# A change to a kernel

A Trainium2 kernel in raw Bass. Each change is traced through the code before it is run; then its result is given, and at the end why.

## The inputs

The reference program's inputs, by name, type and shape:

~~~text
x: float32 [6250, 64]
src: int32 [206250]
dst: int32 [206250]
edge_attr_32: float32 [206250, 32]
L0_gnn_u: float32 [256, 32]
L0_gnn_W1: float32 [96, 64]
L0_gnn_b1: float32 [64]
L0_gnn_W2: float32 [160, 64]
L0_gnn_b2: float32 [64]
L1_gnn_W0: float32 [64, 64]
L1_gnn_b0: float32 [64]
L1_gnn_W1: float32 [64, 64]
L1_gnn_b1: float32 [64]
L1_gnn_W2: float32 [64, 64]
L1_gnn_b2: float32 [64]
L3_gnn_W1: float32 [64, 64]
L3_gnn_b1: float32 [64]
L3_gnn_W2: float32 [64, 64]
L3_gnn_b2: float32 [64]
L3_gnn_W3: float32 [64, 64]
L3_gnn_b3: float32 [64]
~~~

## The kernel

This version passes the check below. Parts that the changes do not touch are left out, as marked.

~~~python
from contextlib import ExitStack
import concourse.bass as bass
from concourse import mybir
P = 128
N = 6250
E = 206250
D = 64
FE = 32
FG = 32
NB = -(-N // P)
NP = NB * P
LAST = N - (NB - 1) * P
GT = 4
UN = 4
T = -(-E // (P * GT * UN)) * GT * UN
NG = T // GT
EP = P * T
PADNODE = 8191
ROW = FE + 4
C_SLO, C_DLO, C_SRC, C_DST = FE, FE + 1, FE + 2, FE + 3
CAP = P
J = NB + 1
SLOTS = NP * J
OVB = SLOTS
ROWS = SLOTS + EP
BIG = 1.0e6
PARTS = 3
ZW = PARTS * D
SG = -(-J // GT)
NS = 4
EPS = 1e-5
F32 = mybir.dt.float32
BF16 = mybir.dt.bfloat16
I32 = mybir.dt.int32
ALU = mybir.AluOpType
ACT = mybir.ActivationFunctionType
AX = mybir.AxisListType.X
class Names:
    pass
class Chain:
    def __init__(self, eng, sem, base):
        self.eng, self.sem, self.base, self.n = eng, sem, base, 0
    def __call__(self, ins, apart=False):
        self.n += 1
        ins.then_inc(self.sem, 1)
        (wait_apart if apart else wait)(self.eng, self.sem, self.base + self.n)
def looped(eng, count, unroll, body):
    for n in range(min(unroll, count)):
        body(n, n)
    rounds = count // unroll
    if rounds > 2:
        with eng.Fori(1, rounds) as i:
            for q in range(unroll):
                body(i * unroll + q, q)
    else:
        for n in range(unroll, rounds * unroll):
            body(n, n % unroll)
    for n in range(max(rounds, 1) * unroll, count):
        body(n, n % unroll)
def wait(eng, sem, value):
    if isinstance(value, int) and value <= 0:
        return
    eng.wait_ge(sem, value)
def wait_apart(eng, sem, value):
    if isinstance(value, int):
        return wait(eng, sem, value)
    value = eng.to_reg(value)
    eng.wait_ge(sem, 1)
    eng.wait_ge(sem, value)
def build(nc, t):
    with ExitStack() as ctx:
        k = Names()
        k.inp = t
        def sb(name, shape, dt=F32):
            return ctx.enter_context(nc.sbuf_tensor(name, shape, dt))
        k.sem = lambda name: ctx.enter_context(nc.semaphore(name))
        k.bank = [ctx.enter_context(nc.psum_tensor(f"bank{i}", [P, 512], F32)) for i in range(8)]
        k.rows_d = nc.dram_tensor("rows_d", (ROWS, ROW), F32, kind="Internal").ap()
        k.a_d = nc.dram_tensor("a_d", (NB, P, J * P), BF16, kind="Internal").ap()
        k.at_d = nc.dram_tensor("at_d", (NB, P, J * P), BF16, kind="Internal").ap()
        k.z_d = nc.dram_tensor("z_d", (NP, D), F32, kind="Internal").ap()
        k.ov_d = nc.dram_tensor("ov_d", (NP, D), F32, kind="Internal").ap()
        k.degov_d = nc.dram_tensor("degov_d", (NP, 1), F32, kind="Internal").ap()
# ... lines 84 to 96 left out
        k.iota = sb("iota", [P, P])
        k.ident = sb("ident", [P, P])
        k.identb = sb("identb", [P, P], BF16)
# ... lines 100 to 154 left out
        layers(nc, k)
def layer_norm(dve, act_sem, std_sem, count, link, k, src, dst):
    link(dve.bn_stats(k.st6[:, :], src), apart=True)
    dve.bn_aggr(k.mv[:, :], k.st6[:, :]).then_inc(act_sem, 1)
# ... lines 159 to 161 left out
    return dve.tensor_scalar(dst, dst, 0.0, None, ALU.max)
def split3(pool, link, z, rem, parts):
    link(pool.tensor_copy(parts[0], z), apart=True)
    link(pool.tensor_tensor(rem, z, parts[0], ALU.subtract), apart=True)
    link(pool.tensor_copy(parts[1], rem), apart=True)
    return pool.tensor_tensor(parts[2], rem, parts[1], ALU.subtract)
def block_of(tile, b):
    return tile[:, bass.ds(b, 1), :].rearrange("p o f -> p (o f)")
def parts_of(tile, b):
    return [tile[:, bass.ds(b, 1), i, :].rearrange("p o f -> p (o f)") for i in range(PARTS)]
def node_rows(dram):
    return dram.rearrange("(b p) f -> p b f", p=P)
def prologue(nc, k):
# ... lines 175 to 191 left out
    with nc.Block() as block:
        @block.sync
        def _(sp):
            x = k.inp["x"]
            sp.wait_ge(s["p_zero"], 1)
            sp.dma_start(k.xres[:, 0:NB - 1, :], x[0:(NB - 1) * P].rearrange("(b p) f -> p b f", p=P)
                         ).then_inc(s["p_x"], 16)
            sp.dma_start(k.xres[0:LAST, NB - 1, :], x[(NB - 1) * P:N]).then_inc(s["p_x"], 16)
            sp.dma_start(k.srci, k.inp["src"]).then_inc(s["p_idx"], 16)
            sp.dma_start(k.dsti, k.inp["dst"]).then_inc(s["p_idx"], 16)
            sp.dma_start(k.w1n[:, :], k.inp["L0_gnn_W1"][0:D]).then_inc(s["p_w"], 16)
            for j in range(GT):
                sp.dma_start(k.w1e4[FE * j:FE * (j + 1), j, :], k.inp["L0_gnn_W1"][D:D + FE]).then_inc(s["p_w"], 16)
            sp.dma_start(k.w2na[:, :], k.inp["L0_gnn_W2"][0:P]).then_inc(s["p_w"], 16)
            sp.dma_start(k.w2u[:, :], k.inp["L0_gnn_W2"][P:P + FG]).then_inc(s["p_w"], 16)
            sp.dma_start(k.u0[:, :], k.inp["u0_in"]).then_inc(s["p_w"], 16)
            for i, w in enumerate((k.inp["L1_gnn_W0"], k.inp["L1_gnn_W1"], k.inp["L1_gnn_W2"], k.inp["L3_gnn_W1"], k.inp["L3_gnn_W2"])):
                sp.dma_start(k.wl[:, i, :], w).then_inc(s["p_w"], 16)
            for i, b in enumerate((k.inp["L0_gnn_b1"], k.inp["L0_gnn_b2"], k.inp["L1_gnn_b0"], k.inp["L1_gnn_b1"], k.inp["L1_gnn_b2"],
                                   k.inp["L3_gnn_b1"], k.inp["L3_gnn_b2"], k.inp["L3_gnn_b3"])):
                sp.dma_start(k.bias[:, i, :], b.partition_broadcast(P)).then_inc(s["p_w"], 16)
            sp.dma_start(k.w3[:, :], k.inp["L3_gnn_W3"]).then_inc(s["p_w"], 16)
            sp.wait_ge(s["p_slot"], 2)
            for b in range(NB):
                sp.dma_start(k.rows_d[b * P * J:(b + 1) * P * J].rearrange("(p j) c -> p (j c)", p=P),
                             k.slotrow).then_inc(s["p_clear"], 16)
            sp.dma_start(node_rows(k.ov_d), k.ovf[:, :, :]).then_inc(s["p_clear"], 16)
            with nc.allow_non_contiguous_dma(reason="one word per node"):
                sp.dma_start(k.degov_d.rearrange("(b p) f -> p (b f)", p=P), k.degov[:, :]).then_inc(s["p_clear"], 16)
            sp.wait_ge(s["p_clear"], 16 * (NB + 2))
        @block.gpsimd
        def _(pool):
            link = Chain(pool, s["p_k"], 0)
            link(pool.iota(k.iota[:, :], [[1, P]], base=0, channel_multiplier=0, allow_small_or_imprecise_dtypes=True))
            link(pool.memset(k.ident[:, :], 0.0))
            link(pool.affine_select(out=k.ident[:, :], in_=k.ident[:, :], compare_op=ALU.not_equal, fill=1.0, base=0,
                                    pattern=[[-1, P]], channel_multiplier=1))
            pool.tensor_copy(k.identb[:, :], k.ident[:, :])
            link(pool.memset(k.notbefore[:, :], -2.0))
            link(pool.affine_select(out=k.notbefore[:, :], in_=k.notbefore[:, :], compare_op=ALU.is_ge, fill=0.0,
                                    base=0, pattern=[[1, P]], channel_multiplier=-1))
            link(pool.memset(k.negfrom[:, :], -1.0))
            link(pool.affine_select(out=k.negfrom[:, :], in_=k.negfrom[:, :], compare_op=ALU.is_ge, fill=0.0,
                                    base=0, pattern=[[-1, P]], channel_multiplier=1))
            pool.memset(k.one1[:, :], 1.0)
            pool.memset(k.onesb[:, :], 1.0).then_inc(s["p_const"], 1)
            def split(b, q):
                wait_apart(pool, s["p_z"], b + 1)
                sub = Chain(pool, s["p_split"], 4 * b)
                sub(split3(pool, sub, block_of(k.zf, b), k.rem[:, :], parts_of(k.z3a, b)))
            looped(pool, NB, 2, split)
        @block.tensor
        def _(pe):
            pe.wait_ge(s["p_const"], 1)
            pe.wait_ge(s["p_w"], 16 * WLOADS)
            pe.wait_ge(s["p_u"], 1)
            pe.matmul(cps[:, 0:D], k.u0b[:, :], k.w2u[:, :], start=True, stop=True).then_inc(s["p_c2"], 1)
            def step(b, q):
                wait_apart(pe, s["p_in"], b + 1)
                pe.transpose(tr[0:D, 0:P], k.lin_in[:, q, :], k.ident[:, :]).then_inc(s["p_tr"], 1)
                pe.wait_ge(s["p_trs"], b + 1)
                pe.matmul(mm[q][:, 0:D], k.linT[:, :], k.w1n[:, :], start=True, stop=True
                          ).then_inc(s["p_mm"], 1)
            looped(pe, NB, 2, step)
        @block.scalar
        def _(act):
            act.wait_ge(s["p_slot"], 2)
            def step(b, q):
                act.wait_ge(s["p_ln"], b + 1)
                act.activation(k.std[:, :], k.mv[:, 1:2], ACT.Sqrt, bias=k.epsc[:, :]).then_inc(s["p_std"], 1)
                act.wait_ge(s["p_tr"], b + 1)
                act.copy(k.linT[:, :], tr[0:D, 0:P]).then_inc(s["p_trs"], 1)
            looped(act, NB, 2, step)
        @block.vector
        def _(dve):
# ... lines 267 to 297 left out
            dve.wait_ge(s["p_w"], 16 * WLOADS)
            dve.tensor_copy(k.u0b[:, :], k.u0[:, 0:1].to_broadcast([FG, P])).then_inc(s["p_u"], 1)
            dve.wait_ge(s["p_c2"], 1)
            link(dve.tensor_tensor(k.c2[:, :], cps[:, 0:D], k.bias[:, 1, :], ALU.add))
# ... lines 302 to 313 left out
            def step(b, q):
                norm(b, q)
                if not (isinstance(b, int) and b == 0):
                    table(b - 1, 1 - q)
            looped(dve, NB, 2, step)
            table(NB - 1, (NB - 1) % 2)
def bucket_stage(nc, k):
# ... lines 321 to 326 left out
    LINKS = 10
    turned = k.bank[0][:, 0:256].bitcast(BF16).rearrange("p (j e) -> p j e", j=GT)
# ... lines 329 to 333 left out
    def counts(q):
        return k.bank[4 + q][:, GT * D:(GT + 1) * D]
    with nc.Block() as block:
        @block.sync
        def _(sp):
            def load(n, q):
                wait(sp, scattered[q], 16 * GT * (n // UN) if isinstance(n, int) else (n - q) * 16)
                sp.dma_start(k.rowbuf[:, q, :, :], k.inp["edge_rows"][:, bass.ds(n * GT, GT), :]).then_inc(loaded[q], 16)
            looped(sp, NG, UN, load)
            for q in range(UN):
                sp.wait_ge(scattered[q], 16 * GT * (NG // UN))
        @block.gpsimd
        def _(pool):
            limit = pool.to_reg(ROWS - 1)
            def scatter(n, q):
                wait_apart(pool, s["pos"], n + 1)
                for j in range(GT):
                    pool.indirect_dma_start(k.rows_d, bass.IndirectOffsetOnAxis(ap=k.posi[:, q, j:j + 1], axis=0),
                                            k.rowbuf[:, q, j, :], None, bounds_check=limit, oob_is_err=False
                                            ).then_inc(scattered[q], 16)
            looped(pool, NG, UN, scatter)
        @block.tensor
        def _(pe):
            def turn(n, q):
                pe.wait_ge(s["onehot"], n + 1)
                wait(pe, s["onehot_ts"], n)
                for j in range(GT):
                    ins = pe.transpose(turned[:, j, :], k.ab[:, q, j, :], k.identb[:, :])
                ins.then_inc(s["onehot_t"], 1)
            def step(n, u):
                q = u % 2
                pe.wait_ge(s["onehot_ts"], n + 1)
                for j in range(GT):
                    if j != shared - 1:
                        last = max(j + 1, shared) - GT
                        wait(pe, s["intra"], GT * n + last)
                    out = same[j]
                    pe.matmul(out, k.abT[:, q, j, :], k.abT[:, q, 0:j + 1, :].rearrange("p j e -> p (j e)"),
                              start=True, stop=False)
                    pe.matmul(out[:, j * P:(j + 1) * P], k.identb[:, :], k.notbefore[:, :], start=False, stop=True
                              ).then_inc(s["same"], 1)
                turn(n + 1, 1 - q)
                wait(pe, s["over"], n - 1)
                wait(pe, s["run"], n)
                for j in range(GT):
                    pe.matmul(picked(q)[:, j, :], k.abT[:, q, j, :], k.run[:, :], start=True, stop=True)
                for j in range(GT):
                    ins = pe.matmul(counts(q), k.ab[:, q, j, :], k.ab[:, q, j, D:2 * D],
                                    start=(j == 0), stop=(j == GT - 1))
                ins.then_inc(s["counted"], 1)
                pe.wait_ge(s["over"], n + 1)
                wait(pe, s["pos"], n)
                pe.matmul(ovbefore, k.negfrom[:, :], k.over[:, q, :], start=True, stop=True)
                pe.matmul(ovtotal, k.onesb[:, :], k.over[:, q, :], start=True, stop=True).then_inc(s["ovcount"], 1)
            turn(0, 0)
            looped(pe, NG, UN, step)
        @block.scalar
        def _(act):
            def keep(n, q):
                wait(act, s["counted"], n - 1)
                act.wait_ge(s["onehot_t"], n + 1)
                act.copy(k.abT[:, q, :, :], turned).then_inc(s["onehot_ts"], 1)
            def step(n, u):
                q = u % 2
                wait(act, s["over"], n - 1)
                for j in range(GT):
                    if j:
                        act.wait_ge(s["intra"], GT * n + j)
                    act.wait_ge(s["same"], GT * n + max(j + 1, shared))
                    act.activation(k.junk[:, 0:(j + 1) * P], same[j], ACT.Relu, bias=k.minus1[:, :],
                                   accum_out=k.intra[:, q, j:j + 1]).then_inc(s["intra"], 1)
                keep(n + 1, 1 - q)
            keep(0, 0)
            looped(act, NG, UN, step)
        @block.vector
        def _(dve):
            def onehot(n, q):
                wait(dve, s["counted"], n - 1)
                val = k.ab_val[:, bass.ds(n * 2 * GT, 2 * GT)]
                dve.tensor_tensor(k.ab[:, q, :, :].rearrange("p j (c e) -> p (j c) e", c=2),
                                  k.iota[:, 0:D].unsqueeze(1).to_broadcast([P, 2 * GT, D]),
                                  val.unsqueeze(2).to_broadcast([P, 2 * GT, D]), ALU.is_equal
                                  ).then_inc(s["onehot"], 1)
            def step(n, u):
                q = u % 2
                link = Chain(dve, s["b_c"], n * LINKS)
                tiles = bass.ds(n * GT, GT)
                onehot(n + 1, 1 - q)
                dve.wait_ge(s["counted"], n + 1)
                dve.tensor_tensor(k.run[0:D, :], counts(q)[0:D, :], k.run[0:D, :], ALU.add).then_inc(s["run"], 1)
                link(dve.tensor_tensor(k.pick[:, :, :], picked(q), k.ab[:, q, :, D:2 * D], ALU.mult))
                link(dve.tensor_reduce(k.sel[:, :], k.pick[:, :, :], AX, ALU.add))
                dve.wait_ge(s["intra"], GT * n + GT)
                link(dve.tensor_tensor(k.rank[:, :], k.sel[:, :], k.intra[:, q, :], ALU.add))
                dve.tensor_tensor(k.over[:, q, :], k.rank[:, :], k.cap[:, tiles], ALU.is_ge).then_inc(s["over"], 1)
                link(dve.scalar_tensor_tensor(k.second[:, :], k.rank[:, :], float(P), k.hop[:, tiles],
                                              ALU.is_ge, ALU.mult))
                link(dve.scalar_tensor_tensor(k.pos[:, :], k.rank[:, :], float(J), k.pos0[:, tiles],
                                              ALU.mult, ALU.add))
                link(dve.tensor_tensor(k.pos[:, :], k.pos[:, :], k.second[:, :], ALU.add))
                dve.wait_ge(loaded[u], 16 * (n // UN) + 16 if isinstance(n, int) else (n - u) * (16 // UN) + 16)
                dve.tensor_copy(k.rowbuf[:, u, :, :].bitcast(I32)[:, :, C_SLO:ROW], meta[:, tiles, :])
                dve.wait_ge(s["ovcount"], n + 1)
                link(dve.tensor_tensor_scan(k.ovseen[:, q, :], k.ones4[:, :], ovtotal, k.ovseen[:, 1 - q, GT - 1:GT],
                                            ALU.mult, ALU.add))
                link(dve.scalar_tensor_tensor(k.ovpos[:, :], ovbefore, float(OVB), k.ovseen[:, q, :],
                                              ALU.add, ALU.add))
                link(dve.tensor_tensor(k.ovpos[:, :], k.ovpos[:, :], k.pos[:, :], ALU.subtract))
                link(dve.tensor_tensor(k.ovpos[:, :], k.ovpos[:, :], k.over[:, q, :], ALU.mult))
                dve.tensor_tensor(k.posi[:, u, :], k.pos[:, :], k.ovpos[:, :], ALU.add).then_inc(s["pos"], 1)
                assert link.n == LINKS
            onehot(0, 0)
            looped(dve, NG, UN, step)
            dve.tensor_copy(k.nov[:, :], k.ovseen[:, (NG - 1) % 2, GT - 1:GT])
def edge_buffers(k):
    at = [0]
    def take(shape, dt):
        n = 1
        for d in shape:
            n *= d
        words = n if dt == F32 else n // 2
        part = k.arena[:, at[0]:at[0] + words]
        at[0] += words
        names = "abcd"[:len(shape)]
        return (part if dt == F32 else part.bitcast(dt)).rearrange(
            f"p ({' '.join(names)}) -> p {' '.join(names)}", **dict(zip(names, shape)))
    k.strip = take((2, J, ROW), F32)
    k.oh = take((SG, GT * 2, P), BF16).rearrange("p g (j e) c -> p g j e c", e=2)
    k.attr = take((2, GT * FE), F32)
    k.dT = take((2, GT, P), BF16)
    k.eT = take((2, P), F32)
    k.atile = take((SG, GT, P), BF16)
    k.attile = take((SG, GT, P), BF16)
    k.msg = take((2, GT, D), F32)
    k.msgrem = take((GT, D), F32)
    k.msg3 = take((2, GT, PARTS, D), BF16)
class Group:
    def __init__(self, b, r, g):
        self.b, self.r, self.g = b, r, g
        self.n, self.q, self.m = SG * b + g, (SG * r + g) % 2, min(GT, J - GT * g)
def edge_stage(nc, k):
    edge_buffers(k)
    strip = [k.sem(f"strip{q}") for q in range(2)]
    a_out = [k.sem(f"a_out{g}") for g in range(SG)]
    at_out = [k.sem(f"at_out{g}") for g in range(SG)]
    s = {n: k.sem(n) for n in ("lanes", "packed", "turned", "a_sum", "at_sum", "e_t", "d_t", "a_kept", "at_kept", "gathered",
                               "message", "parts", "summed", "added", "e_k", "e_c")}
    def group(b, r, g, back=0):
        if g - back < 0:
            b, r, g = b - 1, 1 - r, g + SG
        g -= back
        if isinstance(b, int) and not 0 <= b < NB:
            return None
        return Group(b, r, g)
    a_ps, at_ps, e_t = k.bank[0], k.bank[1], k.bank[3][:, 0:P]
    d_t = k.bank[2][:, 0:256].bitcast(BF16).rearrange("p (j e) -> p j e", j=GT)
    def gat(q):
        return k.bank[4 + q][:, 0:GT * D]
    def tot(q):
        return k.bank[6 + q][:, 0:GT * D].rearrange("p (j f) -> p j f", j=GT)
    def strip_loaded(b, r):
        return 16 * (b // 2) + 16 if isinstance(b, int) else (b - r) * 8 + 16
    with nc.Block() as block:
        @block.sync
        def _(sp):
            def load(b, r):
                src = k.rows_d[bass.ds(b * (P * J), P * J), :] if not isinstance(b, int) else \
                    k.rows_d[b * P * J:(b + 1) * P * J]
                sp.dma_start(k.strip[:, r, :, :], src.rearrange("(p j) c -> p j c", p=P)).then_inc(strip[r], 16)
            def step(b, r, more=True):
                for g in range(SG):
                    t = group(b, r, g)
                    sp.wait_ge(s["a_kept"], t.n + 1)
                    sp.dma_start(k.a_d[bass.ds(b, 1), :, GT * P * g:GT * P * g + t.m * P].rearrange("o p c -> p (o c)"),
                                 k.atile[:, g, 0:t.m, :].rearrange("p j c -> p (j c)")).then_inc(a_out[g], 16)
                    sp.wait_ge(s["at_kept"], t.n + 1)
                    cols = bass.ds(b * P, P)
                    own = t.m if g < SG - 1 else t.m - 1
                    sp.dma_start(k.at_d[GT * g:GT * g + own, :, cols].rearrange("a p c -> p a c"),
                                 k.attile[:, g, 0:own, :]).then_inc(at_out[g], 16)
                    if g == SG - 1:
                        sp.dma_start(k.at_d[bass.ds(b, 1), :, NB * P:J * P].rearrange("o p c -> p (o c)"),
                                     k.attile[:, g, t.m - 1, :]).then_inc(at_out[g], 16)
                if more:
                    sp.wait_ge(s["packed"], SG * b + SG)
                    sp.wait_ge(s["lanes"], SG * b + SG)
                    load(b + 2, r)
            load(0, 0)
            load(1, 1)
            looped(sp, NB - 2, 2, step)
            for b in (NB - 2, NB - 1):
                step(b, b % 2, more=False)
            for g in range(SG):
                sp.wait_ge(a_out[g], 16 * NB)
                sp.wait_ge(at_out[g], 16 * NB * (2 if g == SG - 1 else 1))
        @block.tensor
        def _(pe):
            def front(t):
                wait_apart(pe, s["lanes"], t.n + 1)
                wait(pe, s["e_t"], t.n)
                wait(pe, s["d_t"], t.n)
                pe.wait_ge(s["packed"], t.n + 1)
                pe.transpose(e_t[0:t.m * FE, :], k.attr[:, t.q, 0:t.m * FE], k.ident[:, :])
                for j in range(t.m):
                    ins = pe.transpose(d_t[:, j, :], k.oh[:, t.g, j, 1, :], k.identb[:, :])
                ins.then_inc(s["turned"], 1)
                wait(pe, s["a_kept"], t.n)
                for j in range(t.m):
                    ins = pe.matmul(a_ps[:, j * P:(j + 1) * P], k.oh[:, t.g, j, 0, :], k.oh[:, t.g, j, 1, :],
                                    start=True, stop=True)
                ins.then_inc(s["a_sum"], 1)
                wait(pe, s["at_kept"], t.n)
                for j in range(t.m):
                    ins = pe.matmul(at_ps[:, j * P:(j + 1) * P], k.oh[:, t.g, j, 1, :], k.oh[:, t.g, j, 0, :],
                                    start=True, stop=True)
                ins.then_inc(s["at_sum"], 1)
            def gather(t):
                if t is None:
                    return
                table = parts_of(k.z3a, t.b)
                pe.wait_ge(s["e_t"], t.n + 1)
                pe.wait_ge(s["d_t"], t.n + 1)
                wait(pe, s["message"], t.n - 1)
                for j in range(t.m):
                    out = gat(t.q)[:, j * D:(j + 1) * D]
                    for i in range(PARTS):
                        pe.matmul(out, k.dT[:, t.q, j, :], table[i], start=(i == 0), stop=False)
                    ins = pe.matmul(out, k.eT[:, t.q, :], k.w1e4[:, j, :], start=False, stop=True)
                ins.then_inc(s["gathered"], 1)
            def total(t):
                if t is None:
                    return
                pe.wait_ge(s["parts"], t.n + 1)
                wait(pe, s["added"], t.n - 1)
                for j in range(t.m):
                    for i in range(PARTS):
                        ins = pe.matmul(tot(t.q)[:, j, :], k.oh[:, t.g, j, 0, :], k.msg3[:, t.q, j, i, :],
                                        start=(i == 0), stop=(i == PARTS - 1))
                ins.then_inc(s["summed"], 1)
            def step(b, r):
                for g in range(SG):
                    front(group(b, r, g))
                    gather(group(b, r, g, 1))
                    total(group(b, r, g, 2))
            looped(pe, NB, 2, step)
            last = (NB - 1, (NB - 1) % 2, SG - 1)
            gather(group(*last))
            total(group(*last, 1))
            total(group(*last))
        @block.scalar
        def _(act):
            def message(t):
                if t is None:
                    return
                act.wait_ge(s["gathered"], t.n + 1)
                wait(act, s["parts"], t.n - 1)
                act.activation(k.msg[:, t.q, 0:t.m, :].rearrange("p j f -> p (j f)"), gat(t.q)[:, 0:t.m * D], ACT.Relu
                               ).then_inc(s["message"], 1)
            def step(b, r):
                for g in range(SG):
                    t = group(b, r, g)
                    act.wait_ge(s["turned"], t.n + 1)
                    wait(act, s["gathered"], t.n - 1)
                    act.copy(k.dT[:, t.q, 0:t.m, :], d_t[:, 0:t.m, :]).then_inc(s["d_t"], 1)
                    act.wait_ge(s["a_sum"], t.n + 1)
                    wait(act, a_out[g], b * 16)
                    act.copy(k.atile[:, g, 0:t.m, :].rearrange("p j c -> p (j c)"), a_ps[:, 0:t.m * P]
                             ).then_inc(s["a_kept"], 1)
                    act.wait_ge(s["at_sum"], t.n + 1)
                    wait(act, at_out[g], b * (32 if g == SG - 1 else 16))
                    act.activation(k.attile[:, g, 0:t.m, :].rearrange("p j c -> p (j c)"), at_ps[:, 0:t.m * P],
                                   ACT.Copy, accum_out=k.degp[:, g, bass.ds(b, 1)]).then_inc(s["at_kept"], 1)
                    message(group(b, r, g, 1))
            looped(act, NB, 2, step)
            message(group(NB - 1, (NB - 1) % 2, SG - 1))
        @block.gpsimd
        def _(pool):
            def pack(t):
                if t is None:
                    return
                if t.g == 0:
                    wait_apart(pool, strip[t.r], strip_loaded(t.b, t.r))
                wait_apart(pool, s["turned"], t.n - 1)
                pool.tensor_copy(k.attr[:, t.q, 0:t.m * FE].rearrange("p (j c) -> p j c", c=FE),
                                 k.strip[:, t.r, GT * t.g:GT * t.g + t.m, 0:FE]).then_inc(s["packed"], 1)
            def split(t):
                if t is None:
                    return
                link = Chain(pool, s["e_k"], 3 * t.n)
                wait_apart(pool, s["message"], t.n + 1)
                wait_apart(pool, s["summed"], t.n - 1)
                split3(pool, link, k.msg[:, t.q, 0:t.m, :], k.msgrem[:, 0:t.m, :],
                       [k.msg3[:, t.q, 0:t.m, i, :] for i in range(PARTS)]).then_inc(s["parts"], 1)
            def step(b, r):
                for g in range(SG):
                    pack(group(b, r, g))
                    split(group(b, r, g, 1))
            looped(pool, NB, 2, step)
            split(group(NB - 1, (NB - 1) % 2, SG - 1))
        @block.vector
        def _(dve):
            def lanes(t):
                if t.g == 0:
                    dve.wait_ge(strip[t.r], strip_loaded(t.b, t.r))
                wait(dve, s["summed"], SG * (t.b - 1) + t.g + 1 if not (isinstance(t.b, int) and t.b == 0) else 0)
                val = k.strip[:, t.r, GT * t.g:GT * t.g + t.m, C_SLO:C_DLO + 1]
                dve.tensor_tensor(k.oh[:, t.g, 0:t.m, :, :],
                                  k.iota[:, :].unsqueeze(1).unsqueeze(1).to_broadcast([P, t.m, 2, P]),
                                  val.unsqueeze(3).to_broadcast([P, t.m, 2, P]), ALU.is_equal).then_inc(s["lanes"], 1)
            def keep_e(t):
                if t is None:
                    return
                dve.wait_ge(s["turned"], t.n + 1)
                wait(dve, s["gathered"], t.n - 1)
                dve.tensor_copy(k.eT[0:t.m * FE, t.q, :], e_t[0:t.m * FE, :]).then_inc(s["e_t"], 1)
            def add(t):
                if t is None:
                    return
                dve.wait_ge(s["summed"], t.n + 1)
                wait(dve, s["added"], t.n)
                if t.g < SG - 1:
                    own = k.agg0[:, GT * t.g:GT * t.g + t.m, :]
                    dve.tensor_tensor(own, tot(t.q)[:, 0:t.m, :], own, ALU.add).then_inc(s["added"], 1)
                else:
                    link = Chain(dve, s["e_c"], t.b)
                    own = k.agg0[:, GT * t.g:GT * t.g + t.m - 1, :]
                    link(dve.tensor_tensor(own, tot(t.q)[:, 0:t.m - 1, :], own, ALU.add))
                    own = block_of(k.agg0, t.b)
                    dve.tensor_tensor(own, tot(t.q)[:, t.m - 1, :], own, ALU.add).then_inc(s["added"], 1)
            def step(b, r):
                for g in range(SG):
                    lanes(group(b, r, g))
                    keep_e(group(b, r, g, 1))
                    add(group(b, r, g, 3))
            looped(dve, NB, 2, step)
            last = (NB - 1, (NB - 1) % 2, SG - 1)
            keep_e(group(*last))
            for back in (2, 1, 0):
                add(group(*last, back))
def drained(pool, sem):
    pool.wait_ge(sem, 16)
    pool.dma_reset(range(sem.num, sem.num + 1))
    pool.sem_clear(sem)
def overflow_ends(pool, k, i, sem):
# ... lines 678 to 699 left out
def first_overflow(nc, k):
    sem, step = k.sem("ov_dma"), k.sem("ov_step")
    k.s_ovz = k.sem("ov_zero")
    with nc.Block() as block:
        @block.gpsimd
        def _(pool):
            def link(ins):
                ins.then_inc(step, 1)
                pool.wait_ge(step, 1)
                pool.sem_clear(step)
# ... lines 710 to 712 left out
            with pool.If(nov > 0):
# ... lines 714 to 717 left out
                with pool.Fori(0, nov) as i:
                    src, dst = overflow_ends(pool, k, i, sem)
                    pool.dma_start(k.ovrow[:, :], k.rows_d[bass.ds(i + OVB, 1), 0:FE]).then_inc(sem, 16)
                    drained(pool, sem)
                    pool.dma_start(k.ovp[:, :], k.z_d[bass.ds(dst, 1), :]).then_inc(sem, 16)
# ... lines 723 to 730 left out
                    link(pool.tensor_scalar(k.ovmsg[:, :], k.ovmsg[:, :], 0.0, None, ALU.max))
                    pool.dma_start(k.ov_d[bass.ds(src, 1), :], k.ovmsg[:, :], accum_op=ALU.add).then_inc(sem, 16)
                    drained(pool, sem)
                    pool.dma_start(k.degov_d[bass.ds(dst, 1), :], k.one1[:, :], accum_op=ALU.add).then_inc(sem, 16)
# ... lines 735 to 743 left out
def node_stage(nc, k):
# ... lines 745 to 748 left out
    with nc.Block() as block:
        @block.tensor
        def _(pe):
            def first(b, q):
                pe.wait_ge(s["n_cat"], b + 1)
                pe.transpose(tr[:, 0:P], k.cat[:, q, :], k.ident[:, :]).then_inc(s["n_tr"], 1)
                pe.wait_ge(s["n_trs"], b + 1)
                pe.matmul(mm[q][:, 0:D], k.catT[:, :], k.w2na[:, :], start=True, stop=True
                          ).then_inc(s["n_mm"], 1)
            def second(b, q):
                wait_apart(pe, s["n_in"], b + 1)
                pe.transpose(tr2[0:D, 0:P], k.lin_in[:, q, :], k.ident[:, :]).then_inc(s["n_tr2"], 1)
                pe.wait_ge(s["n_trs2"], b + 1)
                pe.matmul(mm2[q][:, 0:D], k.linT[:, :], w0, start=True, stop=True
                          ).then_inc(s["n_mm2"], 1)
            def step(b, q):
                first(b, q)
                if not (isinstance(b, int) and b == 0):
                    second(b - 1, 1 - q)
            looped(pe, NB, 2, step)
            second(NB - 1, (NB - 1) % 2)
        @block.scalar
        def _(act):
            act.wait_ge(s["n_deg"], 1)
            act.activation(k.dinv1[:, :], k.dtmp[:, :], ACT.Sqrt).then_inc(s["n_root"], 1)
            act.wait_ge(s["n_deg"], 2)
            act.activation(k.dinv3[:, :], k.degp[:, 0, :], ACT.Sqrt).then_inc(s["n_root"], 1)
            def first(b):
                act.wait_ge(s["n_tr"], b + 1)
                act.copy(k.catT[:, :], tr[:, 0:P]).then_inc(s["n_trs"], 1)
            def second(b):
                act.wait_ge(s["n_ln"], b + 1)
                act.activation(k.std[:, :], k.mv[:, 1:2], ACT.Sqrt, bias=k.epsc[:, :]).then_inc(s["n_std"], 1)
                act.wait_ge(s["n_tr2"], b + 1)
                act.copy(k.linT[:, :], tr2[0:D, 0:P]).then_inc(s["n_trs2"], 1)
            def step(b, q):
                first(b)
                if not (isinstance(b, int) and b == 0):
                    second(b - 1)
            looped(act, NB, 2, step)
            second(NB - 1)
        @block.vector
        def _(dve):
            link = Chain(dve, s["n_c"], 0)
            link(dve.tensor_reduce(k.deg[:, :], k.degp[:, :, :].rearrange("p g b -> p b g"), AX, ALU.add))
            link(dve.tensor_tensor(k.deg[:, :], k.deg[:, :], k.degov[:, :], ALU.add))
            dve.tensor_scalar(k.dtmp[:, :], k.deg[:, :], 1.0, None, ALU.max).then_inc(s["n_deg"], 1)
            dve.tensor_scalar(k.degp[:, 0, :], k.deg[:, :], 1.0, None, ALU.add).then_inc(s["n_deg"], 1)
            link(dve.tensor_scalar(k.deg[:, :], k.deg[:, :], 0.0, None, ALU.is_gt))
            dve.wait_ge(s["n_root"], 2)
            link(dve.reciprocal(k.dinv1[:, :], k.dinv1[:, :]))
            link(dve.tensor_tensor(k.dinv1[:, :], k.dinv1[:, :], k.deg[:, :], ALU.mult))
            link(dve.reciprocal(k.dinv3[:, :], k.dinv3[:, :]))
            start = link.n
            def gather(b, q):
                wait_apart(dve, s["n_tr"], b - 1)
                dve.tensor_copy(k.cat[:, q, 0:D], block_of(k.h0, b))
                dve.tensor_tensor(k.cat[:, q, D:2 * D], block_of(k.agg0, b), block_of(k.ovf, b), ALU.add
                                  ).then_inc(s["n_cat"], 1)
            def update(b, q):
                sub = Chain(dve, s["n_c"], start + 5 * b)
                x = block_of(k.xres, b)
                dve.wait_ge(s["n_mm"], b + 1)
                sub(dve.tensor_tensor(k.aggt[:, q, :], mm[q][:, 0:D], k.c2[:, :], ALU.add))
                sub(dve.scalar_tensor_tensor(x, k.aggt[:, q, :], 0.0, x, ALU.max, ALU.add), apart=True)
                wait_apart(dve, s["n_tr2"], b - 1)
                ins = layer_norm(dve, s["n_ln"], s["n_std"], b + 1, sub, k, x, k.lin_in[:, q, :])
                ins.then_inc(s["n_in"], 1)
            def table(b, q):
                dve.wait_ge(s["n_mm2"], b + 1)
                dve.tensor_scalar(block_of(k.zf, b), mm2[q][:, 0:D], k.dinv1[:, bass.ds(b, 1)], None,
                                  ALU.mult).then_inc(s["n_z"], 1)
            def step(b, u):
                q = u % 2
                gather(b, q)
                if not (isinstance(b, int) and b == 0):
                    update(b - 1, 1 - q)
                if not (isinstance(b, int) and b <= 1):
                    table(b - 2, q)
            looped(dve, NB, 4, step)
            update(NB - 1, (NB - 1) % 2)
            table(NB - 2, (NB - 2) % 2)
            table(NB - 1, (NB - 1) % 2)
        @block.gpsimd
        def _(pool):
            def split(b, q):
                wait_apart(pool, s["n_z"], b + 1)
                sub = Chain(pool, s["n_split"], 4 * b)
                sub(split3(pool, sub, block_of(k.zf, b), k.rem[:, :], parts_of(k.z3b, b)))
            looped(pool, NB, 2, split)
# ... lines 839 to 851 left out
    strip, out = [k.sem(f"l_strip{q}") for q in range(NS)], [k.sem(f"l_out{q}") for q in range(2)]
# ... lines 853 to 857 left out
def layer(nc, k, s, strip, out, n, spec, lin0, ln0):
# ... lines 859 to 867 left out
    with nc.Block() as block:
        @block.sync
        def _(sp):
            def load(b, q):
                sp.dma_start(strips[:, q, :, :].rearrange("p j c -> p (j c)"),
                             matrix[bass.ds(b, 1), :, :].rearrange("o p c -> p (o c)")).then_inc(strip[q], 16)
            def step(b, q):
                sp.wait_ge(s["sum"], n0 + b + 1)
                load(b + NS, q)
            for b in range(NS):
                load(b, b)
            looped(sp, NB - NS, NS, step)
        @block.tensor
        def _(pe):
            def half(b, u, lo, hi):
                for a in range(lo, hi):
                    rhs = z3[:, a, :, :] if a < NB else z3[:, bass.ds(b, 1), :, :].rearrange("p o i f -> p (o i) f")
                    ins = pe.matmul(acc[u % 2][:, 0:ZW], strips[:, u, a, :], rhs.rearrange("p i f -> p (i f)"),
                                    start=(a == 0), stop=(a == J - 1))
                return ins
            def turn(b, q):
                wait_apart(pe, s["ready"], n0 + b + 1)
                pe.transpose(tr[0:D, 0:P], k.lin_in[:, q, :], k.ident[:, :]).then_inc(s["tr"], 1)
            def linear(b, q):
                pe.wait_ge(s["trs"], lin0 + b + 1)
                pe.matmul(mm[q][:, 0:D], k.linT[:, :], spec["w"], start=True, stop=True).then_inc(s["mm"], 1)
            def step(b, u):
                pe.wait_ge(strip[u], slot_base(u) + (16 * (b // NS) + 16 if isinstance(b, int)
                                                       else (b - u) * (16 // NS) + 16))
                wait(pe, s["ready"], n0 + b - 1 if not (isinstance(b, int) and b < 2) else 0)
                prev = has_linear and not (isinstance(b, int) and b == 0)
                half(b, u, 0, J // 2)
                if prev:
                    turn(b - 1, (u - 1) % 2)
                half(b, u, J // 2, J).then_inc(s["sum"], 1)
                if prev:
                    linear(b - 1, (u - 1) % 2)
            looped(pe, NB, NS, step)
            if has_linear:
                turn(NB - 1, (NB - 1) % 2)
                linear(NB - 1, (NB - 1) % 2)
        @block.scalar
        def _(act):
            def root(b):
                act.wait_ge(s["ln"], ln0 + b + 1)
                act.activation(k.std[:, :], k.mv[:, 1:2], ACT.Sqrt, bias=k.epsc[:, :]).then_inc(s["std"], 1)
            def keep(b):
                act.wait_ge(s["tr"], lin0 + b + 1)
                act.copy(k.linT[:, :], tr[0:D, 0:P]).then_inc(s["trs"], 1)
            def step(b, q):
                if has_norm:
                    root(b)
                if has_linear:
                    keep(b)
            def store(b, q, rows):
                act.wait_ge(s["ready"], n0 + b + 1)
                act.dma_start(k.inp["out"][bass.ds(b * P, rows), :], k.outb[0:rows, q, :]).then_inc(out[q], 16)
            if is_out:
                looped(act, NB - 1, 2, lambda b, q: store(b, q, P))
                store(NB - 1, (NB - 1) % 2, LAST)
                for q in range(2):
                    act.wait_ge(out[q], 16 * len(range(q, NB, 2)))
            elif has_norm or has_linear:
                looped(act, NB, 2, step)
        @block.vector
        def _(dve):
            LINKS = 2 + spec["loop"] + (spec["dinv"] is not None) + 4 * has_norm
# ... lines 935 to 965 left out
            def step(b, q):
                epilogue(b, q)
                if has_linear and not (isinstance(b, int) and b == 0):
                    table(b - 1, 1 - q)
# ... lines 970 to 973 left out
        def _(pool):
            overflow_sum(pool, k, s["ovdma"], spec["matrix"] == "at")
            pool.sem_inc(s["ov"], 1)
            def split(b, q):
                if has_linear:
                    wait_apart(pool, s["z"], lin0 + b + 1)
                else:
                    wait_apart(pool, s["ready"], n0 + b + 1)
                sub = Chain(pool, splits, 4 * b)
                sub(split3(pool, sub, block_of(k.zf, b), k.rem[:, :], parts_of(z3n, b)))
            if not is_out:
                looped(pool, NB, 2, split)
CAPO = CAP
CAPD = 2 * CAP
WLOADS = 1 + GT + 3 + 5 + 8 + 1
_INS = ["x", "L0_gnn_W1", "L0_gnn_W2", "L1_gnn_W0", "L1_gnn_W1", "L1_gnn_W2", "L3_gnn_W1", "L3_gnn_W2", "L3_gnn_W3",
        "L0_gnn_b1", "L0_gnn_b2", "L1_gnn_b0", "L1_gnn_b1", "L1_gnn_b2", "L3_gnn_b1", "L3_gnn_b2", "L3_gnn_b3"]
def kernel(**inputs):
# ... lines 992 to 1005 left out
    t = {n: nc.dram_tensor(f"in_{n}", a.shape, mybir.dt.from_np(a.dtype), kind="ExternalInput").ap()
         for n, a in arrays.items()}
    t["out"] = nc.dram_tensor("out_x", (N, D), F32, kind="ExternalOutput").ap()
# ... lines 1009 to 1012 left out
~~~

## The check

Each version is built for the chip and then run in the instruction-level simulator with its race detector on. The run must end, and the outputs must be finite and agree with the reference within bounds. A version can fail by a data race, a semaphore race, a deadlock, NaN or inf, wrong values, a read of memory that it has not written, or a refusal by the build. The simulator fills memory that was never written with NaN and refuses most reads of bytes that still belong to an earlier tile.

## Change 1, to the kernel above

~~~diff
--- before.py
+++ after.py
@@ -27,6 +27,7 @@
 PARTS = 3
 ZW = PARTS * D
 SG = -(-J // GT)
+EU = 3
 NS = 4
 EPS = 1e-5
 F32 = mybir.dt.float32
@@ -457,49 +458,51 @@
         names = "abcd"[:len(shape)]
         return (part if dt == F32 else part.bitcast(dt)).rearrange(
             f"p ({' '.join(names)}) -> p {' '.join(names)}", **dict(zip(names, shape)))
-    k.strip = take((2, J, ROW), F32)
-    k.oh = take((SG, GT * 2, P), BF16).rearrange("p g (j e) c -> p g j e c", e=2)
-    k.attr = take((2, GT * FE), F32)
-    k.dT = take((2, GT, P), BF16)
-    k.eT = take((2, P), F32)
+    k.strip = take((EU, J, ROW), F32)
+    k.oh = take((EU, GT * 2, P), BF16).rearrange("p g (j e) c -> p g j e c", e=2)
+    k.ohf = take((EU, GT, P), F32)
+    k.attr = take((EU, GT * FE), F32)
+    k.dT = take((EU, GT, P), BF16)
+    k.eT = take((EU, P), F32)
     k.atile = take((SG, GT, P), BF16)
     k.attile = take((SG, GT, P), BF16)
-    k.msg = take((2, GT, D), F32)
-    k.msgrem = take((GT, D), F32)
-    k.msg3 = take((2, GT, PARTS, D), BF16)
+    k.msg = take((EU, GT, D), F32)
 class Group:
     def __init__(self, b, r, g):
         self.b, self.r, self.g = b, r, g
-        self.n, self.q, self.m = SG * b + g, (SG * r + g) % 2, min(GT, J - GT * g)
+        self.n, self.q, self.m = SG * b + g, (SG * r + g) % EU, min(GT, J - GT * g)
 def edge_stage(nc, k):
     edge_buffers(k)
-    strip = [k.sem(f"strip{q}") for q in range(2)]
+    strip = [k.sem(f"strip{q}") for q in range(EU)]
     a_out = [k.sem(f"a_out{g}") for g in range(SG)]
     at_out = [k.sem(f"at_out{g}") for g in range(SG)]
-    s = {n: k.sem(n) for n in ("lanes", "packed", "turned", "a_sum", "at_sum", "e_t", "d_t", "a_kept", "at_kept", "gathered",
-                               "message", "parts", "summed", "added", "e_k", "e_c")}
+    s = {n: k.sem(n) for n in ("lanes", "lanes_f", "packed", "turned", "a_sum", "at_sum", "e_t", "d_t", "a_kept", "at_kept", "gathered",
+                               "message", "summed", "added", "e_c")}
     def group(b, r, g, back=0):
         if g - back < 0:
-            b, r, g = b - 1, 1 - r, g + SG
+            b, r, g = b - 1, (r - 1) % EU, g + SG
         g -= back
-        if isinstance(b, int) and not 0 <= b < NB:
+        if isinstance(b, int) and b < 0:
             return None
         return Group(b, r, g)
     a_ps, at_ps, e_t = k.bank[0], k.bank[1], k.bank[3][:, 0:P]
     d_t = k.bank[2][:, 0:256].bitcast(BF16).rearrange("p (j e) -> p j e", j=GT)
+    tot = k.bank[4][:, 0:GT * D].rearrange("p (j f) -> p j f", j=GT)
     def gat(q):
-        return k.bank[4 + q][:, 0:GT * D]
-    def tot(q):
-        return k.bank[6 + q][:, 0:GT * D].rearrange("p (j f) -> p j f", j=GT)
+        return k.bank[5 + q][:, 0:GT * D]
+    cuts = [J * i // EU for i in range(EU + 1)]
     def strip_loaded(b, r):
-        return 16 * (b // 2) + 16 if isinstance(b, int) else (b - r) * 8 + 16
+        return 16 * EU * (b // EU) + 16 * EU if isinstance(b, int) else (b - r) * 16 + 16 * EU
+    last = (NB - 1, (NB - 1) % EU, SG - 1)
     with nc.Block() as block:
         @block.sync
         def _(sp):
             def load(b, r):
                 src = k.rows_d[bass.ds(b * (P * J), P * J), :] if not isinstance(b, int) else \
                     k.rows_d[b * P * J:(b + 1) * P * J]
-                sp.dma_start(k.strip[:, r, :, :], src.rearrange("(p j) c -> p j c", p=P)).then_inc(strip[r], 16)
+                src = src.rearrange("(p j) c -> p j c", p=P)
+                for lo, hi in zip(cuts, cuts[1:]):
+                    sp.dma_start(k.strip[:, r, lo:hi, :], src[:, lo:hi, :]).then_inc(strip[r], 16)
             def step(b, r, more=True):
                 for g in range(SG):
                     t = group(b, r, g)
@@ -517,12 +520,12 @@
                 if more:
                     sp.wait_ge(s["packed"], SG * b + SG)
                     sp.wait_ge(s["lanes"], SG * b + SG)
-                    load(b + 2, r)
-            load(0, 0)
-            load(1, 1)
-            looped(sp, NB - 2, 2, step)
-            for b in (NB - 2, NB - 1):
-                step(b, b % 2, more=False)
+                    load(b + EU, r)
+            for b in range(EU):
+                load(b, b)
+            looped(sp, NB - EU, EU, step)
+            for b in range(NB - EU, NB):
+                step(b, b % EU, more=False)
             for g in range(SG):
                 sp.wait_ge(a_out[g], 16 * NB)
                 sp.wait_ge(at_out[g], 16 * NB * (2 if g == SG - 1 else 1))
@@ -535,16 +538,16 @@
                 pe.wait_ge(s["packed"], t.n + 1)
                 pe.transpose(e_t[0:t.m * FE, :], k.attr[:, t.q, 0:t.m * FE], k.ident[:, :])
                 for j in range(t.m):
-                    ins = pe.transpose(d_t[:, j, :], k.oh[:, t.g, j, 1, :], k.identb[:, :])
+                    ins = pe.transpose(d_t[:, j, :], k.oh[:, t.q, j, 1, :], k.identb[:, :])
                 ins.then_inc(s["turned"], 1)
                 wait(pe, s["a_kept"], t.n)
                 for j in range(t.m):
-                    ins = pe.matmul(a_ps[:, j * P:(j + 1) * P], k.oh[:, t.g, j, 0, :], k.oh[:, t.g, j, 1, :],
+                    ins = pe.matmul(a_ps[:, j * P:(j + 1) * P], k.oh[:, t.q, j, 0, :], k.oh[:, t.q, j, 1, :],
                                     start=True, stop=True)
                 ins.then_inc(s["a_sum"], 1)
                 wait(pe, s["at_kept"], t.n)
                 for j in range(t.m):
-                    ins = pe.matmul(at_ps[:, j * P:(j + 1) * P], k.oh[:, t.g, j, 1, :], k.oh[:, t.g, j, 0, :],
+                    ins = pe.matmul(at_ps[:, j * P:(j + 1) * P], k.oh[:, t.q, j, 1, :], k.oh[:, t.q, j, 0, :],
                                     start=True, stop=True)
                 ins.then_inc(s["at_sum"], 1)
             def gather(t):
@@ -553,7 +556,7 @@
                 table = parts_of(k.z3a, t.b)
                 pe.wait_ge(s["e_t"], t.n + 1)
                 pe.wait_ge(s["d_t"], t.n + 1)
-                wait(pe, s["message"], t.n - 1)
+                wait(pe, s["message"], t.n - EU + 1)
                 for j in range(t.m):
                     out = gat(t.q)[:, j * D:(j + 1) * D]
                     for i in range(PARTS):
@@ -563,37 +566,35 @@
             def total(t):
                 if t is None:
                     return
-                pe.wait_ge(s["parts"], t.n + 1)
-                wait(pe, s["added"], t.n - 1)
+                pe.wait_ge(s["lanes_f"], t.n + 1)
+                pe.wait_ge(s["message"], t.n + 1)
+                wait(pe, s["added"], t.n)
                 for j in range(t.m):
-                    for i in range(PARTS):
-                        ins = pe.matmul(tot(t.q)[:, j, :], k.oh[:, t.g, j, 0, :], k.msg3[:, t.q, j, i, :],
-                                        start=(i == 0), stop=(i == PARTS - 1))
+                    ins = pe.matmul(tot[:, j, :], k.ohf[:, t.q, j, :], k.msg[:, t.q, j, :], start=True, stop=True)
                 ins.then_inc(s["summed"], 1)
             def step(b, r):
                 for g in range(SG):
                     front(group(b, r, g))
                     gather(group(b, r, g, 1))
-                    total(group(b, r, g, 2))
-            looped(pe, NB, 2, step)
-            last = (NB - 1, (NB - 1) % 2, SG - 1)
+                    total(group(b, r, g, 3))
+            looped(pe, NB, EU, step)
             gather(group(*last))
-            total(group(*last, 1))
-            total(group(*last))
+            for back in (2, 1, 0):
+                total(group(*last, back))
         @block.scalar
         def _(act):
             def message(t):
                 if t is None:
                     return
                 act.wait_ge(s["gathered"], t.n + 1)
-                wait(act, s["parts"], t.n - 1)
+                wait(act, s["summed"], t.n - EU + 1)
                 act.activation(k.msg[:, t.q, 0:t.m, :].rearrange("p j f -> p (j f)"), gat(t.q)[:, 0:t.m * D], ACT.Relu
                                ).then_inc(s["message"], 1)
             def step(b, r):
                 for g in range(SG):
                     t = group(b, r, g)
                     act.wait_ge(s["turned"], t.n + 1)
-                    wait(act, s["gathered"], t.n - 1)
+                    wait(act, s["gathered"], t.n - EU + 1)
                     act.copy(k.dT[:, t.q, 0:t.m, :], d_t[:, 0:t.m, :]).then_inc(s["d_t"], 1)
                     act.wait_ge(s["a_sum"], t.n + 1)
                     wait(act, a_out[g], b * 16)
@@ -604,8 +605,8 @@
                     act.activation(k.attile[:, g, 0:t.m, :].rearrange("p j c -> p (j c)"), at_ps[:, 0:t.m * P],
                                    ACT.Copy, accum_out=k.degp[:, g, bass.ds(b, 1)]).then_inc(s["at_kept"], 1)
                     message(group(b, r, g, 1))
-            looped(act, NB, 2, step)
-            message(group(NB - 1, (NB - 1) % 2, SG - 1))
+            looped(act, NB, EU, step)
+            message(group(*last))
         @block.gpsimd
         def _(pool):
             def pack(t):
@@ -613,38 +614,35 @@
                     return
                 if t.g == 0:
                     wait_apart(pool, strip[t.r], strip_loaded(t.b, t.r))
-                wait_apart(pool, s["turned"], t.n - 1)
+                wait_apart(pool, s["turned"], t.n - EU + 1)
                 pool.tensor_copy(k.attr[:, t.q, 0:t.m * FE].rearrange("p (j c) -> p j c", c=FE),
                                  k.strip[:, t.r, GT * t.g:GT * t.g + t.m, 0:FE]).then_inc(s["packed"], 1)
-            def split(t):
-                if t is None:
-                    return
-                link = Chain(pool, s["e_k"], 3 * t.n)
-                wait_apart(pool, s["message"], t.n + 1)
-                wait_apart(pool, s["summed"], t.n - 1)
-                split3(pool, link, k.msg[:, t.q, 0:t.m, :], k.msgrem[:, 0:t.m, :],
-                       [k.msg3[:, t.q, 0:t.m, i, :] for i in range(PARTS)]).then_inc(s["parts"], 1)
+            def lanes(t):
+                pool.wait_ge(s["lanes"], t.n + 1)
+                wait(pool, s["summed"], t.n - EU + 1)
+                own = k.oh[:, t.q, 0:t.m, 0, :]
+                pool.tensor_tensor(k.ohf[:, t.q, 0:t.m, :], own, own, ALU.mult).then_inc(s["lanes_f"], 1)
             def step(b, r):
                 for g in range(SG):
                     pack(group(b, r, g))
-                    split(group(b, r, g, 1))
-            looped(pool, NB, 2, step)
-            split(group(NB - 1, (NB - 1) % 2, SG - 1))
+                    lanes(group(b, r, g))
+            looped(pool, NB, EU, step)
         @block.vector
         def _(dve):
             def lanes(t):
                 if t.g == 0:
                     dve.wait_ge(strip[t.r], strip_loaded(t.b, t.r))
-                wait(dve, s["summed"], SG * (t.b - 1) + t.g + 1 if not (isinstance(t.b, int) and t.b == 0) else 0)
+                wait(dve, s["at_sum"], t.n - EU + 1)
+                wait(dve, s["lanes_f"], t.n - EU + 1)
                 val = k.strip[:, t.r, GT * t.g:GT * t.g + t.m, C_SLO:C_DLO + 1]
-                dve.tensor_tensor(k.oh[:, t.g, 0:t.m, :, :],
+                dve.tensor_tensor(k.oh[:, t.q, 0:t.m, :, :],
                                   k.iota[:, :].unsqueeze(1).unsqueeze(1).to_broadcast([P, t.m, 2, P]),
                                   val.unsqueeze(3).to_broadcast([P, t.m, 2, P]), ALU.is_equal).then_inc(s["lanes"], 1)
             def keep_e(t):
                 if t is None:
                     return
                 dve.wait_ge(s["turned"], t.n + 1)
-                wait(dve, s["gathered"], t.n - 1)
+                wait(dve, s["gathered"], t.n - EU + 1)
                 dve.tensor_copy(k.eT[0:t.m * FE, t.q, :], e_t[0:t.m * FE, :]).then_inc(s["e_t"], 1)
             def add(t):
                 if t is None:
@@ -653,22 +651,21 @@
                 wait(dve, s["added"], t.n)
                 if t.g < SG - 1:
                     own = k.agg0[:, GT * t.g:GT * t.g + t.m, :]
-                    dve.tensor_tensor(own, tot(t.q)[:, 0:t.m, :], own, ALU.add).then_inc(s["added"], 1)
+                    dve.tensor_tensor(own, tot[:, 0:t.m, :], own, ALU.add).then_inc(s["added"], 1)
                 else:
                     link = Chain(dve, s["e_c"], t.b)
                     own = k.agg0[:, GT * t.g:GT * t.g + t.m - 1, :]
-                    link(dve.tensor_tensor(own, tot(t.q)[:, 0:t.m - 1, :], own, ALU.add))
+                    link(dve.tensor_tensor(own, tot[:, 0:t.m - 1, :], own, ALU.add))
                     own = block_of(k.agg0, t.b)
-                    dve.tensor_tensor(own, tot(t.q)[:, t.m - 1, :], own, ALU.add).then_inc(s["added"], 1)
+                    dve.tensor_tensor(own, tot[:, t.m - 1, :], own, ALU.add).then_inc(s["added"], 1)
             def step(b, r):
                 for g in range(SG):
                     lanes(group(b, r, g))
                     keep_e(group(b, r, g, 1))
-                    add(group(b, r, g, 3))
-            looped(dve, NB, 2, step)
-            last = (NB - 1, (NB - 1) % 2, SG - 1)
+                    add(group(b, r, g, 5))
+            looped(dve, NB, EU, step)
             keep_e(group(*last))
-            for back in (2, 1, 0):
+            for back in (4, 3, 2, 1, 0):
                 add(group(*last, back))
 def drained(pool, sem):
     pool.wait_ge(sem, 16)
~~~

### Trace

1. Hunks in diff order.
- `EU = 3` is a new constant.
- `edge_buffers`: `strip`, `attr`, `dT`, `eT` and `msg` go from 2 to 3 slots. `oh` goes from `SG` slots to 3. `ohf` (F32) is new; `msgrem` and `msg3` are gone.
- `Group.q` and `group` work modulo 3, and the upper bound test on `b` is gone.
- Semaphores: a third `strip`, new `lanes_f`, no `parts` or `e_k`.
- PSUM: `tot` is bank 4 alone, `gat(q)` is banks 5 to 7.
- SP: three DMAs per strip, prefetch distance 3.
- PE: `oh` by `t.q`, `total` is one fp32 matmul per j, three groups back.
- ACT: slot waits at distance 3; `message` waits on `summed`.
- Pool: `split` is replaced by `lanes`, which fills `ohf`.
- DVE: `lanes` waits on `at_sum` and `lanes_f`; `add` runs five groups back.

2. Constants and indices. NB=49, J=50, SG=13, and the last group has m=2. `self.n` is 13b+g and `self.q` is (13r+g)%3 with r=b%3. Since 13%3=1, q equals n%3. Going back across a block uses `(r - 1) % EU`: b=48, r=0 becomes b=47, r=2, and 47%3=2. `looped(…, NB, 3)` gives b=0,1,2 as ints, `Fori(1, 16)` for 3 to 47, then 48 with r=0. With the bound test gone, no call goes above 48, because all backs are non-negative. Slots rotate consistently.

3. Does the arena hold the new layout? Its size is in left-out lines of `build`. Old words: 3600+6656+256+512+256+3328+3328+512+256+768=19472. New: strip 5400, oh 1536, ohf 1536, attr 384, dT 768, eT 384, atile and attile 6656, msg 768, in all 17432. The new sum is smaller than what already fits. Semaphore count is unchanged (one strip more, one name fewer).

4. Strip loads. `cuts` is [0, 16, 33, 50], so the three DMAs cover all 50 columns without overlap. Each load adds 48. `strip_loaded`: b=0 gives 48; a register b=3, r=0 gives 3*16+48=96, as `16 * EU * (b // EU) + 16 * EU` would; b=48 gives 816, the 17th load. Could early increments of a later DMA satisfy an earlier wait, the case the Trainium skill's DMA page warns of? Only the three DMAs of one load are in flight on a semaphore. The next load in that slot follows `packed` and `lanes` at 13b+13, whose producers waited for the full 48. The wait needs every increment, so it closes. SP: `looped(sp, 46, 3, step)` runs b=0 to 45, loading 3 to 48; the tail runs 46 to 48 with r=1, 2, 0.

5. Slot reuse at distance 3; each wait must show that group n-3 is done, i.e. count n-2.
- `attr`: `pack` waits `turned` n-2; the reader is the e_t transpose, which precedes the increment in PE order.
- `dT` and `eT`: both wait `gathered` n-2.
- `gat(q)`: gather waits `message` n-2, so PE does not enter a bank ACT reads.
- `msg`: `wait(act, s["summed"], t.n - EU + 1)`, reader `total(n-3)`.
- `ohf`: Pool waits `summed` n-2, same reader.
- `oh`: now only three slots. Readers are the d_t transposes, both matmul runs and Pool's `own`. DVE waits `at_sum` n-2 and `lanes_f` n-2. Does `at_sum` cover the earlier transposes and `a_ps` matmuls? The TensorE page says matmuls start and complete in program order, and the last `at_ps` matmul carries the increment. `total` no longer reads `oh`, so dropping the old `summed` wait is sound.

6. Single `tot` bank. `total(t)` waits `added` >= t.n, so every earlier add has finished reading bank 4. `add(t)` waits `summed` t.n+1 before reading. The final group's add reads bank 4 twice; `link` orders the first before the second, which carries `added`. No PE/DVE overlap on bank 4. Each j has `start=True, stop=True` on its own columns; clearing the bank's bits loses no data, since nothing accumulates there.

7. Does that serial bank, with adds five back, deadlock? Take PE step n. `total(n-3)` needs `added` n-3, i.e. add(n-4), done in DVE step n+1 after `lanes(n+1)` and `keep_e(n)`. `lanes(n+1)` needs `at_sum` n-1 (front(n-2)) and `lanes_f` n-1 (Pool `lanes(n-2)`, needing total(n-5)). `keep_e(n)` needs `turned` n+1, from front(n), which PE issued earlier in the same step, and `gathered` n-2. add(n-4) needs total(n-4), PE step n-1. All are earlier.
Pool: `lanes(n)` needs `summed` n-2, total(n-3), in PE step n; front(n) needs only `pack(n)`, which precedes it. `pack(n+1)` follows and on PE is needed only by front(n+1). ACT `message(n-1)` needs gather(n-1), PE step n, and `summed` n-3, PE step n-1. gather(n-1) needs `e_t` and `d_t` at n, from DVE and ACT without circular need.
First trips: Pool `lanes(3)` waits `summed` 1 from `total(0)` in PE step 3; front(3) needs `packed` 4, from before it. No cycle.

8. Drain, L=636. PE's last step does total(L-3), then gather(L), totals L-2, L-1, L. DVE does `keep_e(L)`, then adds L-4 to L. total(L-2) needs add(L-3), whose total was in PE step L; total(L) needs `message(L)`, issued after ACT's loop. Pool's lanes have no lag, so all 637 are in the loop. Counts close.

9. Operands and written bytes. Pool `tensor_tensor` takes bf16 SBUF operands and writes F32 SBUF; no PSUM. It squares 0/1, exact, and comes after `lanes` t.n+1. Each core handles its own partitions, so pack and lanes need no cross-core wait. The plain register waits there match the form `sub(split3(...))` already makes on Pool. The fp32 matmul has both operands F32. `ohf` and `msg` are read only for j < t.m, as written.
For m=2, `eT` rows 64 to 127 are read but not rewritten: n=12 uses slot 0, filled whole by n=9, so they are finite. The matching zero rows of `w1e4` lie in left-out lines, and that access is unchanged.

10. Values. The old three-part bf16 sum is replaced by one fp32 product with a 0/1 matrix, no coarser. Order of adds to `agg0` still follows `added`. Left-out stages could use the dropped names, but no printed line does.

11. No fault was found. The riskiest access is `oh` reuse after three groups, closed by `wait(dve, s["at_sum"], t.n - EU + 1)` with the `lanes_f` wait beside it; next is the lone `tot` bank, closed by `wait(pe, s["added"], t.n)`. The forecast is a pass, with residual doubt only over left-out lines.

Verdict before the run: it passes the check (chance of passing: 88 in 100).

### Result

The version passed the check.

## Why change 1 passed

A near version was refused by the build:

~~~text
AssertionError: tensor_tensor on nc.gpsimd: is_equal with in0 dt.float32, in1 dt.float32 and out dt.float32 has no Pool-engine datapath: with a floating-point out the Pool engine runs only pow, or add, subtract and mult on floating-point inputs (neuron-cc: NCC_IBIR766 "the Pool engine only supports pow/add/subtract/mult for float TensorTensor", or NCC_IXCG966 / NCC_IXCG083 when in0 is a 32- or 64-bit integer); use nc.vector.tensor_tensor
  line 630, in _: looped(pool, NB, EU, step)
  line 50, in looped: body(n, n)
  line 629, in step: lanes(group(b, r, g))
  line 624, in lanes: pool.tensor_tensor(k.ohf[:, t.q, 0:t.m, :], k.iota[:, :].unsqueeze(1).to_broadcast([P, t.m, P]),
~~~

From that version to this one:

~~~diff
--- before.py
+++ after.py
@@ -520,5 +520,4 @@
                 if more:
                     sp.wait_ge(s["packed"], SG * b + SG)
-                    sp.wait_ge(s["lanes_f"], SG * b + SG)
                     sp.wait_ge(s["lanes"], SG * b + SG)
                     load(b + EU, r)
@@ -620,8 +619,8 @@
                                  k.strip[:, t.r, GT * t.g:GT * t.g + t.m, 0:FE]).then_inc(s["packed"], 1)
             def lanes(t):
+                pool.wait_ge(s["lanes"], t.n + 1)
                 wait(pool, s["summed"], t.n - EU + 1)
-                val = k.strip[:, t.r, GT * t.g:GT * t.g + t.m, C_SLO]
-                pool.tensor_tensor(k.ohf[:, t.q, 0:t.m, :], k.iota[:, :].unsqueeze(1).to_broadcast([P, t.m, P]),
-                                   val.unsqueeze(2).to_broadcast([P, t.m, P]), ALU.is_equal).then_inc(s["lanes_f"], 1)
+                own = k.oh[:, t.q, 0:t.m, 0, :]
+                pool.tensor_tensor(k.ohf[:, t.q, 0:t.m, :], own, own, ALU.mult).then_inc(s["lanes_f"], 1)
             def step(b, r):
                 for g in range(SG):
@@ -635,4 +634,5 @@
                     dve.wait_ge(strip[t.r], strip_loaded(t.b, t.r))
                 wait(dve, s["at_sum"], t.n - EU + 1)
+                wait(dve, s["lanes_f"], t.n - EU + 1)
                 val = k.strip[:, t.r, GT * t.g:GT * t.g + t.m, C_SLO:C_DLO + 1]
                 dve.tensor_tensor(k.oh[:, t.q, 0:t.m, :, :],
~~~

The change gives Pool a new job, filling the float32 `ohf` that feeds the float32 `total` matmul. The near version built it there with `ALU.is_equal` on float32 `iota` and `strip` data, and the build refused it. By the message, for `tensor_tensor` with a floating-point output Pool runs only pow, or add, subtract and mult on floating-point inputs. That rule comes from the message.

Here DVE keeps the comparison and writes bf16 `oh`. Pool then runs `pool.tensor_tensor(k.ohf[:, t.q, 0:t.m, :], own, own, ALU.mult)`, an allowed operation; 0 and 1 squared are unchanged.

The rewrite moves Pool's read from `strip` to `oh`, and the waits follow. `pool.wait_ge(s["lanes"], t.n + 1)` puts the read after DVE's write. `wait(dve, s["lanes_f"], t.n - EU + 1)` holds DVE off a slot until Pool has read group n-3; `at_sum` covers only TensorE's reads. SP no longer needs its `lanes_f` wait before `load(b + EU, r)`, because of `strip`'s columns Pool now reads only those in `pack`, covered by `packed`. Leaving out either new wait was not run.

On a chip. No chip run of this version is shown, and a pass in the simulator leaves that open.

The trace in hindsight. Step 5 decided it: it gave `oh` two sets of readers and closed both with `at_sum` and `lanes_f`. Step 7, recounted, holds: add(n-4) falls in DVE step n+1 and needs only earlier work. The sums 19472 and 17432 words, 816 for `strip` and L=636 also hold. Step 9 left a gap: it checked Pool's memory, dtypes and the exact square, but not whether Pool has `ALU.mult` for a floating-point output, which is where the near version failed. The pass settles that operation, and the doubts resting on left-out lines in steps 3 (arena size) and 9 (zero rows of `w1e4`) for this check.

To carry over. When elementwise work moves to Pool, check the ALU operation against the output and input dtypes; if the fix makes Pool read another buffer, recheck both the wait for its producer and the wait before that buffer's slot is rewritten.
